# Chain of three attention layers and an up-down filtered leaky activation

A Trainium2 kernel in raw Bass, and a series of changes to it. Each change is traced through the code, then its result is given.

The kernel runs 16 images of 256 channels by 32 × 32 positions through three attention layers and a last stage that upsamples, applies a leaky activation and downsamples. Channels lie on partitions as two tiles of 128, and a loop over periods overlaps three images, named `b`, `i` and `j`, in one instruction stream per engine. In the last stage the Tensor engine writes products to banks 6 and 7 of `ps`, and the Vector engine brings them back to SBUF with 32 × 32 block transposes in `wide_turned`, `short_turned` and `result3`; the products of `tall` are instead read by the Scalar engine's Relu and by `leaky`. Many SBUF buffers overlay earlier ones: `zs` and `d1` lie on `k2`, `u1` on `qe`, and the buffers from `qT0` to `region_end` lie on the closed scope of `hi1` and `lo1`. Apart from the set-up signals, hand-overs between engines are ordered by counting semaphores whose targets grow with the image number.

## The inputs

The reference program's inputs, by name, type and shape:

~~~text
x: float32 [16, 256, 32, 32]
L0_conv_Wq: float32 [128, 256]
L0_conv_bq: float32 [128]
L0_conv_Wk: float32 [128, 256]
L0_conv_bk: float32 [128]
L0_conv_Wv: float32 [128, 256]
L0_conv_bv: float32 [128]
L0_conv_Wr: float32 [256, 128]
L0_conv_br: float32 [256]
L0_conv_gamma: float32 [256]
L0_conv_beta: float32 [256]
L0_conv_running_mean: float32 [256]
L0_conv_running_var: float32 [256]
L1_conv_gn_scale: float32 [256]
L1_conv_gn_bias: float32 [256]
L1_conv_w_qkv: float32 [768, 256]
L1_conv_b_qkv: float32 [768]
L1_conv_w_proj: float32 [256, 256]
L1_conv_b_proj: float32 [256]
L2_conv_norm1_w: float32 [256]
L2_conv_norm1_b: float32 [256]
L2_conv_kv_w: float32 [512, 256]
L2_conv_kv_b: float32 [512]
L2_conv_norm2_w: float32 [256]
L2_conv_norm2_b: float32 [256]
L2_conv_out_w: float32 [256, 256]
L2_conv_out_b: float32 [256]
L3_conv_bias: float32 [256]
L3_conv_up_filter: float32 [12]
L3_conv_down_filter: float32 [12]
~~~

## The kernel

This version passes the check below. Parts that the changes do not touch are left out, as marked.

~~~python
from contextlib import ExitStack
import concourse.bass as bass
from concourse import mybir
ALU = mybir.AluOpType
ACT = mybir.ActivationFunctionType
AX_X = mybir.AxisListType.X
F32 = mybir.dt.float32
F32R = mybir.dt.float32r
B, C, H, W = 16, 256, 32, 32
P = 128
CT = C // P
N = H * W
HALF = N // 2
NT = N // P
CR = C // 2
Q4 = 4
HEADS, DH = 8, 32
GROUPS4 = HEADS // Q4
UNITS = GROUPS4 * 2
STACK = 3 * DH
EPS = 1e-5
UPH = 2 * H
TAPS = 12
ROOT2 = float(2.0 ** 0.5)
SLOPE = 0.2
VEC = {}
# ... lines 27 to 30 left out
NVEC = sum(n for _, n in VEC.values())
LEAD = 2
STEPS = UNITS * NT
SIDE = {
# ... lines 35 to 47 left out
OF_B, OF_J = ("q1", "k1", "v1"), ("l0", "corr", "soft", "av", "wr", "stats1", "norm1", "q0", "k0", "v0")
FIRST = [name for names in SIDE.values() for name in names if name.startswith(OF_J)]
def beside(n, i, j):
    for name in SIDE.get(n, ()):
        if name == "copy_x" or name.startswith(OF_B) or (i is not None and not name.startswith(OF_J)) \
                or (j is not None and name.startswith(OF_J)):
            yield name
START = 1
class Signal:
    def __init__(self, sem, per_image, size=1):
        self.sem, self.per_image, self.size = sem, per_image, size
    def __call__(self, image, k):
        image, away = image if isinstance(image, tuple) else (image, 0)
        return image * (self.per_image * self.size) + ((away * self.per_image + k) * self.size + START)
def number(image):
    return image[0] + image[1] if isinstance(image, tuple) else image
def chain_kernel(nc, x, weights, vectors, rows, filters, consts, out):
    with ExitStack() as ctx:
        def sb(name, shape, dt=F32, over=None):
            return (over or ctx).enter_context(nc.sbuf_tensor(name, shape, dt))
        looped = []
        def signal(name, per_image, size=1):
            made = Signal(ctx.enter_context(nc.semaphore(name)), per_image, size)
            if per_image:
                looped.append(made)
            return made
        ps = ctx.enter_context(nc.psum_tensor("ps", [P, 8, HALF], F32))
        wq0 = sb("wq0", [P, CT, 3 * CR])
        wr0 = sb("wr0", [P, C])
        wqk1 = sb("wqk1", [P, CT, 4 * P])
        wv1 = sb("wv1", [P, CT, C])
        wp1 = sb("wp1", [P, CT, C])
        wkv2 = sb("wkv2", [P, CT, 2 * C])
        wo2 = sb("wo2", [P, CT, C])
        vec = sb("vec", [P, NVEC])
        rowc = sb("rowc", [P, 3 * C])
        ident = sb("ident", [P, P])
        avg8 = sb("avg8", [P, P])
        avg16 = sb("avg16", [P, P])
        up_m = sb("up_m", [P, P])
        dn_m = sb("dn_m", [P, UPH])
        inv0 = sb("inv0", [P, CT])
        add0 = sb("add0", [P, CT])
        minus_half = sb("minus_half", [P, CT])
        b_z = sb("b_z", [P, CT])
        xb = sb("xb", [P, CT, N])
        xa = sb("xa", [P, CT, N])
        st6 = sb("st6", [P, 3, CT, 2, 6])
        mv = sb("mv", [P, 3, CT, 2])
        sq = sb("sq", [P, 3, CT])
        gm = sb("gm", [P, 3, CT, 2])
        gsq = sb("gsq", [P, 3, CT])
        gve = sb("gve", [P, 3, CT])
        rstd = sb("rstd", [P, 3, CT])
        ga = sb("ga", [P, 3, CT])
        gma = sb("gma", [P, 3, CT])
        gb = sb("gb", [P, 3, CT])
        pick = sb("pick", [8 * Q4, 4, P])
        spare = sb("spare", [P, 1])
        xn1 = sb("xn1", [P, CT, N])
        ks = sb("ks", [P, HEADS, N], F32R)
        qs = sb("qs", [P, UNITS, Q4, HALF], F32R)
        vo = sb("vo", [P, NT, HEADS, DH])
        mxh = sb("mxh", [P, 4 * Q4, 2])
        sumh = sb("sumh", [P, 2, 4 * Q4, 2])
        apart = sb("apart", [P, 4 * Q4, 2])
        rsum = sb("rsum", [P, 4 * Q4])
        stat = sb("stat", [P, 2, 4 * Q4])
        mrow = sb("mrow", [4 * Q4, P], F32R)
        srow = sb("srow", [8 * Q4, P])
        prob = sb("prob", [P, 2, Q4, HALF])
        recs = sb("recs", [P, HALF])
        att1 = sb("att1", [P, GROUPS4, N])
        with ExitStack() as own:
            hi1 = sb("hi1", [P, 2, N], F32R, over=own)
            lo1 = sb("lo1", [P, 2, N], F32R, over=own)
        qT0 = sb("qT0", [P, H, 32])
        kT0 = sb("kT0", [P, H, 32])
        vT0 = sb("vT0", [P, W, 32])
        mx0 = sb("mx0", [P, 32])
        sum0 = sb("sum0", [P, 32])
        cmx = sb("cmx", [P, C])
        ctx2 = sb("ctx2", [P, CT, C])
        sb("region_end", [P, 192])
        slots0 = xn1
        e0, pT0 = (slots0[:, m, :].rearrange("p (c n) -> p c n", n=32) for m in range(2))
        y0 = e0
        yc0 = qT0
        xn2 = sb("xn2", [P, CT, N])
        o3 = xn2
        rmx = sb("rmx", [P, NT])
        qsum = sb("qsum", [P, NT])
        qrec = sb("qrec", [P, NT])
        cmc = sb("cmc", [P, CT])
        crec = sb("crec", [P, CT])
        with ExitStack() as own:
            u2 = sb("u2", [P, 2, 2, 2, HALF], over=own)
        k2 = sb("k2", [P, NT, C])
        qe = sb("qe", [P, NT, C])
        with ExitStack() as own:
            v2 = sb("v2", [P, NT, C + 1], over=own)
        t1 = sb("t1", [P, CT, N])
        sb("v2_end", [P, NT])
        qc = k2[:, :, :].rearrange("p t c -> p (t c)").rearrange("p (a n) -> p a n", a=CT)
        o2 = qe[:, :, :].rearrange("p t c -> p (t c)").rearrange("p (a n) -> p a n", a=CT)
        zs = qc
        d1 = qc
        u1 = o2
        def v(name, i=0):
            at = VEC[name][0]
            return vec[:, at + i:at + i + 1]
        def vv(name):
            at, n = VEC[name]
            return vec[:, at:at + n]
        def both(at=6):
            return ps[:, at:at + 2, :].rearrange("p a n -> p (a n)")
        def gn_ps(n):
            return ps[:, 7 if n == 2 else 6, 0:2 * CT].rearrange("p (c s) -> p c s", s=2)
        consts_in = signal("consts_in", 0)
        prep_v = signal("prep_v", 0)
        prep_p = signal("prep_p", 0)
        x_in = signal("x_in", 2, 16)
        xa_in = signal("xa_in", 1, 16)
        l0_mm = signal("l0_mm", 3)
        l0_sb = signal("l0_sb", 3)
        tr0 = signal("tr0", 3)
        corr0 = signal("corr0", 1)
        mx0_ok = signal("mx0_ok", 1)
        sub0 = signal("sub0", 1)
        exp0 = signal("exp0", 1)
        pT0_ok = signal("pT0_ok", 1)
        sum0_ok = signal("sum0_ok", 2)
        av0 = signal("av0", 1)
        y0_ok = signal("y0_ok", 1)
        yc0_ok = signal("yc0_ok", 1)
        wr_mm = signal("wr_mm", 2)
        res0 = signal("res0", 2)
        x1_ok = signal("x1_ok", 2)
        gn_v = [signal(f"gn_v{n}", 12) for n in range(3)]
        gn_mm = [signal(f"gn_mm{n}", 1) for n in range(3)]
        gn_p = [signal(f"gn_p{n}", 1) for n in range(3)]
        xn1_ok = signal("xn1_ok", 2)
        qk1_mm = signal("qk1_mm", 8)
        hi1_ok = signal("hi1_ok", 8)
        lo1_ok = signal("lo1_ok", 8)
        stack_ok = [signal(f"stack_ok{g}", 6 * Q4, 16) for g in range(GROUPS4)]
        v1_mm = signal("v1_mm", 2)
        v1_ok = signal("v1_ok", 4)
# ... lines 196 to 243 left out
        hd_mm = signal("hd_mm", 4)
        d1_ok = signal("d1_ok", 4)
        wd_mm = signal("wd_mm", 2)
        o3_ok = signal("o3_ok", 2)
        stored = signal("stored", 2, 16)
        loads = [(wq0, weights["wq0"]), (wr0, weights["wr0"]), (wqk1, weights["wqk1"]), (wv1, weights["wv1"]),
                 (wp1, weights["wp1"]), (wkv2, weights["wkv2"]), (wo2, weights["wo2"]), (vec, vectors),
                 (rowc, rows), (ident, consts["ident"]), (avg8, consts["avg8"]), (avg16, consts["avg16"]),
                 (pick, consts["pick"]),
                 (up_m, filters["up_m"]), (dn_m, filters["dn_m"])]
        PREP_V = 4
        PREP_P = 5
        MAX_BANKS = (2, 3, 5)
# ... lines 257 to 270 left out
        def spread_bank(t):
            return MAX_BANKS[(Q4 * NT * ((t + 1) % UNITS) + 2) % 3]
        def turn_at(n):
            return (n - 1) // NT + 1 if n % NT == NT - LEAD else None
# ... lines 275 to 281 left out
            def load(j):
                for ct in range(CT):
                    sp.dma_start(xb[:, ct, :], x[number(j), ct * P:(ct + 1) * P, :]).then_inc(x_in.sem, 16)
# ... lines 285 to 307 left out
            def rows_in(b, u):
                sp.wait_ge(row_ok.sem, row_ok(b, 2 * u + 1))
                sp.dma_start(qs[STACK:STACK + 1, u % UNITS, :, :].bitcast(F32), mrow[:, :].bitcast(F32))\
                    .then_inc(row_in.sem, 16)
            def store(i, ct):
                sp.wait_ge(o3_ok.sem, o3_ok(i, ct + 1))
                sp.dma_start(out[number(i), ct * P:(ct + 1) * P, :], o3[:, ct, :]).then_inc(stored.sem, 16)
            def side(name, b, i, j):
                if name == "copy_x":
                    copy_x(b, i, j)
                elif name in ("q1", "k1"):
                    stack(b, i, 1, int(name == "k1"))
                elif name in ("q0", "k0"):
                    stack(j, b, 0, int(name == "k0"))
                elif name in ("wd0", "wd1"):
                    store(i, int(name[2]))
            def first():
                load(0)
                for name in FIRST:
                    side(name, None, None, 0)
                rows_in(0, 0)
# ... lines 329 to 336 left out
            def last(i):
                for names in SIDE.values():
                    for name in names:
                        if not name.startswith(OF_B + OF_J) and name != "copy_x":
                            side(name, None, i, None)
# ... lines 342 to 355 left out
            def side(name, b, i, j):
                if name in ("norm1a", "norm2a", "norm3a"):
                    n = int(name[4]) - 1
                    pool.wait_ge(gn_v[n].sem, gn_v[n](j if n == 0 else i, 9))
                    pool.tensor_tensor(rstd[:, n, :], gve[:, n, :], minus_half[:, :], ALU.pow).then_inc(gn_p[n].sem, 1)
            def first():
                for name in FIRST:
                    side(name, None, None, 0)
            def period(b, i, j):
                for n in range(STEPS):
                    b, i, j = copied(pool, n, b, i, j)
                    for name in [*beside(2 * n, i, j), *beside(2 * n + 1, i, j)]:
                        side(name, b, i, j)
            def last(i):
                for names in SIDE.values():
                    for name in names:
                        if not name.startswith(OF_B + OF_J):
                            side(name, None, i, None)
            periods(pool, first, period, last)
        @block.vector
        def _(dve):
# ... lines 377 to 379 left out
            def prepared(ins):
                nonlocal done
                done += 1
                ins.then_inc(prep_v.sem, 1)
# ... lines 384 to 397 left out
                def step(ins):
                    nonlocal k
                    k += 1
                    ins.then_inc(gn_v[n].sem, 1)
                def last():
                    dve.wait_ge(gn_v[n].sem, gn_v[n](i, k))
                return step, last
            def stats(n, i, src, ct):
                step, last = stepper(n, i, ct)
                for half in range(2):
                    ins = dve.bn_stats(st6[:, n, ct, half, :], src[:, ct, half * HALF:(half + 1) * HALF])
                step(ins)
                if ct < CT - 1:
# ... lines 411 to 438 left out
            def apply_norm(n, dst, src, ok):
                for ct in range(CT):
                    dve.tensor_scalar(dst[:, ct, :], src[:, ct, :], ga[:, n, ct:ct + 1], gb[:, n, ct:ct + 1],
                                      ALU.mult, ALU.add).then_inc(ok.sem, 1)
            def turn(j, m):
                dst, pattern = ((qT0, "p (h w) -> p h w"), (kT0, "p (h w) -> p h w"), (vT0, "p (h w) -> p w h"))[m]
                dve.wait_ge(l0_sb.sem, l0_sb(j, m + 1))
                dve.transpose(dst[:, :, :], slots0[:, m % 2, :].rearrange(pattern, h=H)).then_inc(tr0.sem, 1)
# ... lines 447 to 454 left out
            def weights0(j):
                dve.wait_ge(exp0.sem, exp0(j, 1))
                dve.transpose(pT0, e0).then_inc(pT0_ok.sem, 1)
                dve.tensor_reduce(sum0[:, :], e0, AX_X, ALU.add).then_inc(sum0_ok.sem, 1)
                dve.wait_ge(sum0_ok.sem, sum0_ok(j, 1))
                dve.reciprocal(sum0[:, :], sum0[:, :]).then_inc(sum0_ok.sem, 1)
# ... lines 461 to 468 left out
            def residual0(j, ct):
                dve.wait_ge(wr_mm.sem, wr_mm(j, ct + 1))
                dve.scalar_tensor_tensor(out=xb[:, ct, :], in0=both(), scalar=inv0[:, ct:ct + 1], in1=xb[:, ct, :],
                                         op0=ALU.mult, op1=ALU.add).then_inc(res0.sem, 1)
                dve.wait_ge(res0.sem, res0(j, ct + 1))
                dve.tensor_scalar(xb[:, ct, :], xb[:, ct, :], add0[:, ct:ct + 1], None, ALU.add).then_inc(x1_ok.sem, 1)
            def low(b, g, part):
                k = 2 * g + part
                for hf in range(2):
                    at = slice(hf * HALF, (hf + 1) * HALF)
                    dve.wait_ge(hi1_ok.sem, hi1_ok(b, 2 * k + hf + 1))
                    dve.scalar_tensor_tensor(out=lo1[:, part, at], in0=ps[:, 6 + hf, :], scalar=v("b_qk", k),
# ... lines 481 to 512 left out
            def rows_turned(b, t):
                dve.wait_ge(row_mm.sem, row_mm(b, t + 1))
                dve.wait_ge(row_in.sem, row_in(b, t))
                dve.tensor_copy(mrow[:, :], ps[0:4 * Q4, spread_bank(t), 0:P]).then_inc(row_ok.sem, 1)
                dve.tensor_copy(srow[:, :], ps[0:8 * Q4, spread_bank(t), 0:P]).then_inc(row_ok.sem, 1)
            def reciprocals_in(b, u):
                dve.wait_ge(spread_mm.sem, spread_mm(b, u + 1))
                dve.wait_ge(att_ok.sem, att_ok(b, u))
                dve.tensor_copy(recs[:, :], ps[:, spread_bank(u + 1), :]).then_inc(spread_ok.sem, 1)
            def normalise(b, u):
                g, th = u // 2, u % 2
                dve.wait_ge(av_mm.sem, av_mm(b, (u + 1) * NT))
                dve.wait_ge(spread_ok.sem, spread_ok(b, u + 1))
                dve.tensor_tensor(att1[:, g, th * HALF:(th + 1) * HALF], ps[:, 4, :], recs[:, :],
                                  ALU.mult).then_inc(att_ok.sem, 1)
            def residual1(i, ct):
                dve.wait_ge(proj_mm.sem, proj_mm(i, ct + 1))
                dve.wait_ge(xa_in.sem, xa_in(i, 1))
                dve.scalar_tensor_tensor(out=xa[:, ct, :], in0=both(), scalar=v("b_proj", ct), in1=xa[:, ct, :],
                                         op0=ALU.add, op1=ALU.add).then_inc(x2_ok.sem, 1)
            def kv_in(i, m):
                if m == 0:
                    dve.memset(v2[:, :, C:C + 1], 1.0).then_inc(ones2.sem, 1)
                for t in (2 * m, 2 * m + 1):
                    dve.wait_ge(kv_mm.sem, kv_mm(i, t + 1))
                    dve.tensor_tensor(k2[:, t, :], ps[:, 6 + t % 2, 0:C], rowc[:, C:2 * C], ALU.add).then_inc(kv_ok.sem, 1)
                    dve.tensor_tensor(v2[:, t, 0:C], ps[:, 6 + t % 2, C:2 * C], rowc[:, 2 * C:3 * C],
                                      ALU.add).then_inc(kv_ok.sem, 1)
            def k_maxima(i, b, m):
                if m == 0:
                    dve.wait_ge(kv_ok.sem, kv_ok(i, 2 * NT))
                    if b is not None:
                        dve.wait_ge(stack_ok[1].sem, stack_ok[1](b, 6 * Q4))
                dve.tensor_reduce(cmx[:, m * P:(m + 1) * P], k2[:, :, m * P:(m + 1) * P].rearrange("p t d -> p d t"),
                                  AX_X, ALU.max).then_inc(cmx_ok.sem, 1)
            def q_maxima(m):
                at = slice(4 * m, 4 * m + 4)
                dve.tensor_reduce(rmx[:, at], k2[:, at, :], AX_X, ALU.max, negate=True).then_inc(rmx_ok.sem, 1)
            def k_maxima_joined(i):
                dve.wait_ge(cmt_mm.sem, cmt_mm(i, 1))
                dve.tensor_reduce(cmc[:, :], ps[:, 6, 0:C].rearrange("p (a n) -> p a n", a=CT), AX_X, ALU.max)\
                    .then_inc(cmc_ok.sem, 1)
            def spread_in(i):
                dve.wait_ge(cmb_mm.sem, cmb_mm(i, 1))
                dve.tensor_copy(cmx[:, :], ps[:, 7, 0:C]).then_inc(cmb_ok.sem, 1)
            def k_less_max(i, m):
                at = slice(4 * m, 4 * m + 4)
                dve.wait_ge(cmb_ok.sem, cmb_ok(i, 1))
                dve.wait_ge(qe_ok.sem, qe_ok(i, 4 * m + 4))
                dve.tensor_tensor(k2[:, at, :], k2[:, at, :], cmx[:, :].unsqueeze(1).to_broadcast([P, 4, C]),
                                  ALU.subtract).then_inc(ksub.sem, 1)
            def q_normalise(i):
                dve.wait_ge(qe_ok.sem, qe_ok(i, NT))
                dve.reciprocal(qrec[:, :], qsum[:, :]).then_inc(qrec_ok.sem, 1)
                dve.wait_ge(qrec_ok.sem, qrec_ok(i, 1))
                for t in range(NT):
                    dve.tensor_scalar(qe[:, t, :], qe[:, t, :], qrec[:, t:t + 1], float(C) ** -0.5,
                                      ALU.mult, ALU.mult).then_inc(qn_ok.sem, 1)
            def context_in(i, ct):
                dve.wait_ge(ctx_mm.sem, ctx_mm(i, ct + 1))
                dve.reciprocal(crec[:, ct:ct + 1], ps[:, 6 + ct, C:C + 1]).then_inc(crec_ok.sem, 1)
                dve.wait_ge(crec_ok.sem, crec_ok(i, ct + 1))
                dve.tensor_scalar(ctx2[:, ct, :], ps[:, 6 + ct, 0:C], crec[:, ct:ct + 1], None,
                                  ALU.mult).then_inc(ctx_ok.sem, 1)
            def q_turned(i, m):
                for hf in range(2):
                    dve.wait_ge(qt_mm.sem, qt_mm(i, 2 * m + hf + 1))
                    dve.tensor_copy(qc[:, m, hf * HALF:(hf + 1) * HALF], ps[:, 6 + hf, :]).then_inc(qc_ok.sem, 1)
            def z_in(i, ct):
                dve.wait_ge(z_mm.sem, z_mm(i, ct + 1))
                dve.scalar_tensor_tensor(out=zs[:, ct, :], in0=both(), scalar=b_z[:, ct:ct + 1], in1=xn2[:, ct, :],
                                         op0=ALU.add, op1=ALU.add).then_inc(zs_ok.sem, 1)
                dve.wait_ge(zs_ok.sem, zs_ok(i, ct + 1))
                dve.transpose(t1[:, ct, :].rearrange("p (c h) -> p h c", h=H),
                              zs[:, ct, :].rearrange("p (h w) -> p h w", w=W)).then_inc(t1_ok.sem, 1)
            def wide_turned(i, ct, half):
                dve.wait_ge(wu_mm.sem, wu_mm(i, 2 * ct + half + 1))
                dve.transpose(u1[:, half, :].rearrange("p (c w) -> p c w", w=W),
                              both().rearrange("p (c h) -> p c h", h=H)).then_inc(u1_ok.sem, 1)
            def leaky(i, ct, q):
                dve.wait_ge(relu_ok.sem, relu_ok(i, 4 * ct + q + 1))
                tile = u2[:, q // 2, q % 2, :, :].rearrange("p a n -> p (a n)")
                dve.scalar_tensor_tensor(out=tile, in0=both(), scalar=SLOPE, in1=tile,
                                         op0=ALU.mult, op1=ALU.add).then_inc(u2_ok.sem, 1)
            def short_turned(i, ct, half):
                dve.wait_ge(hd_mm.sem, hd_mm(i, 2 * ct + half + 1))
                for p in range(2):
                    ins = dve.transpose(d1[:, p, :].rearrange("p (h c) -> p c h", h=H)[:, 16 * half:16 * half + 16, :],
                                        ps[:, 6 + p, :].rearrange("p (c w) -> p c w", w=W))
                ins.then_inc(d1_ok.sem, 1)
            def result3(i, ct):
                dve.wait_ge(wd_mm.sem, wd_mm(i, ct + 1))
                dve.transpose(o3[:, ct, :].rearrange("p (h w) -> p h w", w=W),
                              both().rearrange("p (h c) -> p h c", h=H)).then_inc(o3_ok.sem, 1)
            def side(name, b, i, j):
                digit = int(name[-1]) if name[-1].isdigit() else None
                if name in ("l0q", "l0k", "l0v"):
                    turn(j, "qkv".index(name[2]))
                elif name == "soft0":
                    less_max(j)
                elif name == "soft2":
                    weights0(j)
                elif name == "av3":
                    result0(j)
                elif name in ("wr0", "wr1"):
                    residual0(j, digit)
                elif name in ("stats1a", "stats1b"):
                    ct = "ab".index(name[-1])
                    dve.wait_ge(x1_ok.sem, x1_ok(j, ct + 1))
                    stats(0, j, xb, ct)
                elif name == "norm1a":
                    variances(0, j)
                elif name == "norm1b":
                    factors(0, j, "gn1_scale", "gn1_bias")
                    if b is not None:
                        dve.wait_ge(v1_mm.sem, v1_mm(b, 2))
                    apply_norm(0, xn1, xb, xn1_ok)
                elif name in ("q0", "k0"):
                    low(j, 0, int(name == "k0"))
                elif name in ("q1", "k1"):
                    low(b, 1, int(name == "k1"))
                elif name == "v0":
                    values_in(j, 0)
                elif name == "v1":
                    values_in(b, 1)
                elif name in ("proj0", "proj1"):
                    residual1(i, digit)
                elif name in ("stats2a", "stats2b"):
                    ct = "ab".index(name[-1])
                    dve.wait_ge(x2_ok.sem, x2_ok(i, ct + 1))
                    stats(1, i, xa, ct)
                elif name == "norm2a":
                    variances(1, i)
                elif name == "norm2b":
                    factors(1, i, "gn2_scale", "gn2_bias")
                    dve.wait_ge(stored.sem, stored(i, 0))
                    apply_norm(1, xn2, xa, xn2_ok)
                elif name.startswith("kv"):
                    kv_in(i, digit)
                elif name in ("kmax0", "kmax1"):
                    k_maxima(i, b, digit)
                elif name in ("rmax0", "rmax1"):
                    q_maxima(digit)
                elif name == "kmaxT":
                    k_maxima_joined(i)
                elif name == "spread":
                    spread_in(i)
                elif name in ("ksub0", "ksub1"):
                    k_less_max(i, digit)
                elif name == "qn":
                    q_normalise(i)
                elif name in ("context0", "context1"):
                    context_in(i, digit)
                elif name in ("qT0", "qT1"):
# ... lines 667 to 720 left out
            def last(i):
                normalise(i, UNITS - 1)
                for names in SIDE.values():
                    for name in names:
                        if not name.startswith(OF_B + OF_J):
                            side(name, None, i, None)
            periods(dve, first, period, last)
        @block.scalar
        def _(act):
# ... lines 730 to 749 left out
            def halves(b, t):
                act.wait_ge(join_v.sem, join_v(b, 2 * t + 2))
                act.activation(apart[:, :, :], apart[:, :, :], ACT.Exp).then_inc(apart_ok.sem, 1)
            def qkv0(j, b, m):
# ... lines 754 to 756 left out
                if m == 2:
                    act.wait_ge(tr0.sem, tr0(j, 1))
                act.activation(slots0[:, m % 2, :], both(), ACT.Identity, bias=v(("bq", "bk", "bv")[m]))\
                    .then_inc(l0_sb.sem, 1)
            def high(b, g, part):
                k = 2 * g + part
                for hf in range(2):
                    act.wait_ge(qk1_mm.sem, qk1_mm(b, 2 * k + hf + 1))
                    if g == 1 and hf == 0:
                        act.wait_ge(stack_ok[0].sem, stack_ok[0](b, 6 * Q4))
                    act.activation(hi1[:, part, hf * HALF:(hf + 1) * HALF], ps[:, 6 + hf, :], ACT.Identity,
                                   bias=v("b_qk", k)).then_inc(hi1_ok.sem, 1)
            def side(name, b, i, j):
                digit = int(name[-1]) if name[-1].isdigit() else None
                if name in ("l0q", "l0k", "l0v"):
                    qkv0(j, b, "qkv".index(name[2]))
                elif name == "soft1":
                    act.wait_ge(sub0.sem, sub0(j, 1))
                    act.activation(e0, e0, ACT.Exp).then_inc(exp0.sem, 1)
                elif name in ("q0", "k0"):
                    high(j, 0, int(name == "k0"))
                elif name in ("q1", "k1"):
                    high(b, 1, int(name == "k1"))
                elif name in ("qe0", "qe1"):
                    act.wait_ge(rmx_ok.sem, rmx_ok(i, digit + 1))
                    for t in range(4 * digit, 4 * digit + 4):
                        act.activation(qe[:, t, :], k2[:, t, :], ACT.Exp, bias=rmx[:, t:t + 1],
                                       accum_out=qsum[:, t:t + 1]).then_inc(qe_ok.sem, 1)
                elif name in ("kexp0", "kexp1"):
                    at = slice(4 * digit, 4 * digit + 4)
                    act.wait_ge(ksub.sem, ksub(i, digit + 1))
                    act.activation(k2[:, at, :], k2[:, at, :], ACT.Exp).then_inc(ke_ok.sem, 1)
                elif name in ("o20", "o21"):
                    act.wait_ge(o2_mm.sem, o2_mm(i, digit + 1))
                    act.activation(o2[:, digit, :], both(), ACT.Copy).then_inc(o2_ok.sem, 1)
                elif name == "gelu":
                    act.wait_ge(gn_v[2].sem, gn_v[2](i, 12))
                    for ct in range(CT):
                        act.activation(o2[:, ct, :], o2[:, ct, :], ACT.Gelu, bias=gb[:, 2, ct:ct + 1],
                                       scale=ga[:, 2, ct:ct + 1]).then_inc(g2_ok.sem, 1)
                elif name.startswith("hu"):
                    ct, q = int(name[2]), digit
                    act.wait_ge(hu_mm.sem, hu_mm(i, 4 * ct + q + 1))
                    act.activation(u2[:, q // 2, q % 2, :, :].rearrange("p a n -> p (a n)"), both(), ACT.Relu,
                                   scale=1.0 - SLOPE).then_inc(relu_ok.sem, 1)
            def first():
# ... lines 803 to 824 left out
            def last(i):
                for names in SIDE.values():
                    for name in names:
                        if not name.startswith(OF_B + OF_J):
                            side(name, None, i, None)
            periods(act, first, period, last)
        @block.tensor
        def _(pe):
# ... lines 833 to 835 left out
            def product(dst, pairs):
                for n, (lhsT, rhs) in enumerate(pairs):
                    ins = pe.matmul(dst, lhsT, rhs, start=(n == 0), stop=(n == len(pairs) - 1))
                return ins
            def both_halves(weights, src, signal):
                for hf in range(2):
                    ins = product(ps[:, 6 + hf, :], [(w, s[:, hf * HALF:(hf + 1) * HALF]) for w, s in zip(weights, src)])
                ins.then_inc(signal.sem, 1)
            def channel_tiles(t):
                return [t[:, ct, :] for ct in range(CT)]
            def average(n, i, matrix):
                pe.wait_ge(gn_v[n].sem, gn_v[n](i, 5))
                pe.matmul(gn_ps(n), matrix[:, :], mv[:, n, :, :], start=True, stop=True).then_inc(gn_mm[n].sem, 1)
# ... lines 849 to 860 left out
            def max_products(b, m, pair, i=None):
# ... lines 862 to 865 left out
                for e in range(2):
# ... lines 867 to 873 left out
                    pe.matmul(ps[:, MAX_BANKS[k % 3], :], qs[0:STACK, u, head, (s // 2) * P:(s // 2 + 1) * P],
                              ks[0:STACK, (u // 2) * Q4 + head, e * HALF:(e + 1) * HALF],
                              start=True, stop=True).then_inc(max_mm.sem, 1)
            def turn(b, t, joined=True):
# ... lines 878 to 885 left out
            def spread(b, t):
                pe.wait_ge(row_ok.sem, row_ok(b, 2 * t + 2))
                for a in range(4):
                    ins = pe.matmul(ps[:, spread_bank(t), a * P:(a + 1) * P], pick[:, a, :], srow[:, :],
                                    start=True, stop=True)
                ins.then_inc(spread_mm.sem, 1)
# ... lines 892 to 912 left out
            def one_column(bank):
                pe.matmul(ps[:, bank, 0:1], ident[:, :], ident[:, 0:1], start=True, stop=True)
# ... lines 915 to 948 left out
            def qk1(b, i, g, part):
# ... lines 950 to 958 left out
                for hf in range(2):
                    if part == 1:
                        pe.wait_ge(lo1_ok.sem, lo1_ok(b, 2 * (k - 1) + hf + 1))
                    if part == 1 and hf == 1 and g == 0 and i is not None:
                        pe.wait_ge(gn_v[2].sem, gn_v[2](i, 6))
                    product(ps[:, 6 + hf, :], [(wqk1[:, kt, k * P:(k + 1) * P], xn1[:, kt, hf * HALF:(hf + 1) * HALF])
                                               for kt in range(CT)]).then_inc(qk1_mm.sem, 1)
            def v1(b, i, g):
# ... lines 967 to 984 left out
            def kv(i, m):
                if m == 0:
                    pe.wait_ge(xn2_ok.sem, xn2_ok(i, 2))
                for t in (2 * m, 2 * m + 1):
                    if t >= 2:
                        pe.wait_ge(kv_ok.sem, kv_ok(i, 2 * (t - 1)))
                    product(ps[:, 6 + t % 2, :],
                            [(xn2[:, kt, t * P:(t + 1) * P], wkv2[:, kt, :]) for kt in range(CT)]).then_inc(kv_mm.sem, 1)
            def maxima_turned(i):
                pe.wait_ge(cmx_ok.sem, cmx_ok(i, CT))
                for ct in range(CT):
                    ins = pe.transpose(ps[:, 6, ct * P:(ct + 1) * P], cmx[:, ct * P:(ct + 1) * P], ident[:, :])
                ins.then_inc(cmt_mm.sem, 1)
            def maxima_spread(i):
                pe.wait_ge(cmc_ok.sem, cmc_ok(i, 1))
                for ct in range(CT):
                    ins = pe.matmul(ps[:, 7, ct * P:(ct + 1) * P], cmc[:, ct:ct + 1].to_broadcast([P, P]),
                                    ident[:, :], start=True, stop=True)
                ins.then_inc(cmb_mm.sem, 1)
            def context(i, j, ct):
                if ct == 0:
                    pe.wait_ge(ke_ok.sem, ke_ok(i, 2))
                    if j is not None:
                        pe.wait_ge(sub0.sem, sub0(j, 1))
                product(ps[:, 6 + ct, 0:C + 1],
                        [(k2[:, t, ct * P:(ct + 1) * P], v2[:, t, :]) for t in range(NT)]).then_inc(ctx_mm.sem, 1)
            def q_turned(i, j, m):
                if m == 0:
                    pe.wait_ge(qn_ok.sem, qn_ok(i, NT))
                    if j is not None:
                        pe.wait_ge(y0_ok.sem, y0_ok(j, 1))
                    else:
                        pe.wait_ge(ctx_ok.sem, ctx_ok(i, CT))
                for hf in range(2):
                    if m == 1:
                        pe.wait_ge(qc_ok.sem, qc_ok(i, 1 + hf))
                    for t in range(4):
                        ins = pe.transpose(ps[:, 6 + hf, t * P:(t + 1) * P], qe[:, 4 * hf + t, m * P:(m + 1) * P],
                                           ident[:, :])
                    ins.then_inc(qt_mm.sem, 1)
            def o2_product(i, j, ct):
                if ct == 0:
                    pe.wait_ge(qc_ok.sem, qc_ok(i, 4))
                    if j is not None:
                        pe.wait_ge(res0.sem, res0(j, 2))
                else:
                    pe.wait_ge(o2_ok.sem, o2_ok(i, 1))
                both_halves([ctx2[:, kt, ct * P:(ct + 1) * P] for kt in range(CT)], channel_tiles(qc), o2_mm)
            def z_product(i, j, ct):
                if ct == 0:
                    pe.wait_ge(g2_ok.sem, g2_ok(i, 2))
                    if j is not None:
                        pe.wait_ge(v1_ok.sem, v1_ok(j, 2))
                else:
                    pe.wait_ge(zs_ok.sem, zs_ok(i, 1))
                both_halves([wo2[:, kt, ct * P:(ct + 1) * P] for kt in range(CT)], channel_tiles(o2), z_mm)
            def wide(i, ct, half):
                if half == 1:
                    pe.wait_ge(u1_ok.sem, u1_ok(i, 2 * ct + 1))
                elif ct == 1:
                    pe.wait_ge(o3_ok.sem, o3_ok(i, 1))
                else:
                    pe.wait_ge(t1_ok.sem, t1_ok(i, CT))
                for p in range(2):
                    rows = slice(64 * p, 64 * p + 64)
                    ins = pe.matmul(ps[:, 6 + p, :], up_m[rows, :],
                                    t1[rows, ct, half * HALF:(half + 1) * HALF],
                                    start=True, stop=True)
                ins.then_inc(wu_mm.sem, 1)
            def tall(i, ct, q):
                if q == 0:
                    pe.wait_ge(u1_ok.sem, u1_ok(i, 2 * ct + 2))
                else:
                    pe.wait_ge(u2_ok.sem, u2_ok(i, 4 * ct + q))
                for g in range(2):
                    rows = slice(64 * g, 64 * g + 64)
                    ins = pe.matmul(ps[:, 6 + g, :], up_m[rows, :], u1[rows, q // 2, (q % 2) * HALF:(q % 2 + 1) * HALF],
                                    start=True, stop=True)
                ins.then_inc(hu_mm.sem, 1)
            def short(i, ct, half):
                if half == 0:
                    pe.wait_ge(u2_ok.sem, u2_ok(i, 4 * ct + 4))
                else:
                    pe.wait_ge(d1_ok.sem, d1_ok(i, 2 * ct + 1))
                for p in range(2):
                    for g in range(2):
                        ins = pe.matmul(ps[64 * g:64 * g + 64, 6 + p, :], dn_m[:, :], u2[:, half, p, g, :],
                                        start=True, stop=True)
                ins.then_inc(hd_mm.sem, 1)
            def narrow(i, ct):
                pe.wait_ge(d1_ok.sem, d1_ok(i, 2 * ct + 2))
                for hh in range(2):
                    for p in range(2):
                        ins = pe.matmul(ps[64 * p:64 * p + 64, 6 + hh, :], dn_m[:, :],
                                        d1[:, p, hh * HALF:(hh + 1) * HALF],
                                        start=True, stop=True)
                ins.then_inc(wd_mm.sem, 1)
            def side(name, b, i, j):
                digit = int(name[-1]) if name[-1].isdigit() else None
                if name in ("l0q", "l0k", "l0v"):
                    qkv0(b, i, j, "qkv".index(name[2]))
                elif name.startswith("corr"):
                    scores0(i, j, digit)
                elif name.startswith("av"):
                    values0(i, j, digit)
                elif name in ("wr0", "wr1"):
                    wr(i, j, digit)
                elif name == "norm1a":
                    if i is not None:
                        pe.wait_ge(o2_ok.sem, o2_ok(i, 2))
                    average(0, j, avg8)
                elif name in ("q0", "k0"):
                    qk1(j, i, 0, int(name == "k0"))
                elif name in ("q1", "k1"):
                    qk1(b, i, 1, int(name == "k1"))
                elif name == "v0":
                    v1(j, i, 0)
                elif name == "v1":
                    v1(b, i, 1)
                elif name in ("proj0", "proj1"):
                    proj(b, i, digit)
                elif name == "norm2a":
                    if b is not None:
                        pe.wait_ge(v1_ok.sem, v1_ok(b, 4))
                    average(1, i, avg16)
                elif name == "norm3a":
                    if j is not None:
                        pe.wait_ge(lo1_ok.sem, lo1_ok(j, 2))
                    average(2, i, avg16)
                elif name.startswith("kv"):
                    kv(i, digit)
                elif name == "kmaxT":
                    maxima_turned(i)
                elif name == "spread":
                    maxima_spread(i)
                elif name in ("context0", "context1"):
                    context(i, j, digit)
                elif name in ("qT0", "qT1"):
                    q_turned(i, j, digit)
                elif name in ("o20", "o21"):
                    o2_product(i, j, digit)
                elif name.startswith("z"):
                    z_product(i, j, digit)
                elif name.startswith("wu"):
                    wide(i, int(name[2]), digit)
                elif name.startswith("hu"):
                    tall(i, int(name[2]), digit)
                elif name.startswith("hd"):
                    short(i, int(name[2]), digit)
                elif name.startswith("wd"):
                    narrow(i, digit)
            def first():
                for name in FIRST:
                    side(name, None, None, 0)
                for m in range(NT):
                    max_products(0, m, 0)
                    max_products(0, m, 1)
                turn(0, 0)
                pe.wait_ge(row_ok.sem, row_ok(0, 2))
# ... lines 1144 to 1166 left out
            def last(i):
                values(i, STEPS - 1)
                for names in SIDE.values():
                    for name in names:
                        if not name.startswith(OF_B + OF_J):
                            side(name, None, i, None)
            periods(pe, first, period, last)
def kernel(x, **w):
# ... lines 1175 to 1177 left out
    def tiles(a):
        a = np.asarray(a)
        return np.ascontiguousarray(a.reshape(-1, P, a.shape[-1]).transpose(1, 0, 2))
    def toeplitz(taps, index):
        padded = np.concatenate([np.asarray(taps)[::-1], np.zeros(1, np.float32)])
        return padded[np.where((index >= 0) & (index < TAPS), index, TAPS)]
# ... lines 1184 to 1204 left out
    row = np.concatenate([b_qkv[:, :, 2].reshape(-1), a[L2 + "kv_b"]])
    arrays["rows"] = np.ascontiguousarray(np.broadcast_to(row, (P, row.size)))
    wide = toeplitz(a[L3 + "up_filter"], 2 * np.arange(W)[:, None] - np.arange(UPH)[None] + 6)
    arrays["up_m"] = np.zeros((2, 2, W, 2, UPH), np.float32)
# ... lines 1209 to 1223 left out
    ap = {k: nc.dram_tensor("in_" + k, t.shape, mybir.dt.from_np(t.dtype), kind="ExternalInput").ap()
          for k, t in arrays.items()}
    out = nc.dram_tensor("out", (B, C, N), F32, kind="ExternalOutput").ap()
    chain_kernel(nc, ap["x"], ap, ap["vectors"], ap["rows"], ap, ap, out)
    got = run_bass_kernel_spmd(nc, [{"in_" + k: t for k, t in arrays.items()}], core_ids=[0])
    return got.results[0]["out"].reshape(B, C, H, W)
~~~

## The check

Each version is built for the chip and then run in the instruction-level simulator with its race detector on. The run must end, and the outputs must be finite and agree with the reference within bounds. A version can fail by a data race (a PSUM bank conflict among them), a semaphore race, a deadlock, NaN or inf, wrong values, a read of memory that it has not written, or a refusal by the build. The simulator fills memory that was never written with NaN and refuses most reads of bytes that still belong to an earlier tile.

## Change 1, to the kernel above

~~~diff
--- before.py
+++ after.py
@@ -583,7 +583,7 @@
                 dve.scalar_tensor_tensor(out=zs[:, ct, :], in0=both(), scalar=b_z[:, ct:ct + 1], in1=xn2[:, ct, :],
                                          op0=ALU.add, op1=ALU.add).then_inc(zs_ok.sem, 1)
                 dve.wait_ge(zs_ok.sem, zs_ok(i, ct + 1))
-                dve.transpose(t1[:, ct, :].rearrange("p (c h) -> p h c", h=H),
+                dve.transpose(t1[:, ct, :].rearrange("p (h c) -> p h c", h=H),
                               zs[:, ct, :].rearrange("p (h w) -> p h w", w=W)).then_inc(t1_ok.sem, 1)
             def wide_turned(i, ct, half):
                 dve.wait_ge(wu_mm.sem, wu_mm(i, 2 * ct + half + 1))
@@ -596,10 +596,8 @@
                                          op0=ALU.mult, op1=ALU.add).then_inc(u2_ok.sem, 1)
             def short_turned(i, ct, half):
                 dve.wait_ge(hd_mm.sem, hd_mm(i, 2 * ct + half + 1))
-                for p in range(2):
-                    ins = dve.transpose(d1[:, p, :].rearrange("p (h c) -> p c h", h=H)[:, 16 * half:16 * half + 16, :],
-                                        ps[:, 6 + p, :].rearrange("p (c w) -> p c w", w=W))
-                ins.then_inc(d1_ok.sem, 1)
+                dve.transpose(d1[:, half, :].rearrange("p (c h) -> p c h", h=H),
+                              both().rearrange("p (c w) -> p c w", w=W)).then_inc(d1_ok.sem, 1)
             def result3(i, ct):
                 dve.wait_ge(wd_mm.sem, wd_mm(i, ct + 1))
                 dve.transpose(o3[:, ct, :].rearrange("p (h w) -> p h w", w=W),
@@ -1048,7 +1046,7 @@
                 for p in range(2):
                     rows = slice(64 * p, 64 * p + 64)
                     ins = pe.matmul(ps[:, 6 + p, :], up_m[rows, :],
-                                    t1[rows, ct, half * HALF:(half + 1) * HALF],
+                                    t1[rows, ct, :].rearrange("p (h c) -> p c h", h=H)[:, 16 * half:16 * half + 16, :],
                                     start=True, stop=True)
                 ins.then_inc(wu_mm.sem, 1)
             def tall(i, ct, q):
@@ -1076,7 +1074,7 @@
                 for hh in range(2):
                     for p in range(2):
                         ins = pe.matmul(ps[64 * p:64 * p + 64, 6 + hh, :], dn_m[:, :],
-                                        d1[:, p, hh * HALF:(hh + 1) * HALF],
+                                        d1[:, :, p * HALF:(p + 1) * HALF].rearrange("q a (c h) -> q h a c", h=H)[:, 16 * hh:16 * hh + 16, :, :],
                                         start=True, stop=True)
                 ins.then_inc(wd_mm.sem, 1)
             def side(name, b, i, j):
~~~

The change stores `t1` as (h c) and `d1` as (half, c, h), merges the two transposes of `short_turned` into one, and has `wide` and `narrow` read both buffers through rearranged views. Two things are to be checked: whether the view of `d1` in `narrow` streams columns in the (h, c) order that `result3` unpacks, and whether the view of `t1` in `wide` streams the (c, h) order that `wide_turned` unpacks.

`short` fills bank `6 + p` from `u2[:, half, p, g, :]`, 16 channels by 32 columns, so `both()` viewed as `"p (c w) -> p c w"` lists channel 16p + c'. The merged transpose stores row h of it at column (16p + c')·32 + h of `d1[:, half, :]`. In `narrow`, `p * HALF:(p + 1) * HALF` keeps bank p's 16 channels, a is the half, and the cut view gives 16 × 2 × 16 = 512 columns ordered by h, then 16a + c'. `result3` unpacks 32 channels per row, which is that order. Each call raises `d1_ok` once, so the wait for `2 * ct + 2` covers both halves. The next channel tile's transpose waits for `hd_mm` of matmuls queued behind `narrow`, since that tile's first `wide` waits for `o3_ok(i, 1)`, and the Trainium skill's "TensorE: Matmul & The Clock Gate" states that matmuls complete in program order.

`z_in` stores channel c of row h at column 32h + c. The view in `wide` streams c from `16 * half` for 16 channels, each with 32 rows: 512 columns per bank in (c, h) order. `wide_turned` reads `"p (c h) -> p c h"`, 16 channels from each bank, so the orders agree.

Verdict: it passes the check.

Result: the version passed the check.

## Change 2, on top of change 1

~~~diff
--- before.py
+++ after.py
@@ -128,7 +128,7 @@
         sum0 = sb("sum0", [P, 32])
         cmx = sb("cmx", [P, C])
         ctx2 = sb("ctx2", [P, CT, C])
-        sb("region_end", [P, 192])
+        sb("region_end", [P, 64])
         slots0 = xn1
         e0, pT0 = (slots0[:, m, :].rearrange("p (c n) -> p c n", n=32) for m in range(2))
         y0 = e0
~~~

The change shrinks the padding tile `region_end` from 192 to 64 columns, so `xn2` and every tile allocated after it start 128 columns earlier. Two things are to be checked: whether any bytes that `xn2` shares with `lo1` have their accesses ordered by semaphores and are never live for both, and whether the later overlays, `u2` with `k2` and `qe`, and `v2` with `t1`, keep their relative extents.

`hi1` and `lo1` take 2048 columns each inside `with ExitStack() as own:`, which closes before `qT0` is allocated. Counted from `hi1`'s start, `lo1` covers columns 2048 to 4095, and `qT0` to `ctx2` reuse 3 × 1024 + 32 + 32 + 256 + 512 = 3904. With 64 more, `xn2` starts at 3968, so `xn2[:, 0, 0:128]` lies on `lo1[:, 1, 896:1024]`.

In `norm2b` the Vector engine waits for `stored(i, 0)`, which counts output stores, and then writes `xn2`. The printed wait for image b's transfers out of these bytes is `stack_ok[1](b, 6 * Q4)`, 24 transfers of 16, in `k_maxima`. It stands behind `kv_ok(i, 2 * NT)`, and `kv` first waits for `xn2_ok(i, 2)`, so it comes only after both writes of `xn2`. A transfer of `k1` can still be reading `lo1` when `xn2` is written.

The later overlays shift together: `u2` is 4096 columns on 2048 + 2048, and `v2` is 2056 on 2048 + 8. The fault is the unordered write of `xn2` over `lo1`, a data race.

Verdict: it fails with a data race.

Result: the version failed with a data race.

~~~text
RaceCondition: Single-core race (core 0)
WRITE(xn2) without proper synchronization with prior op READ(lo1) that updates stack_ok1 to 625, but this WRITE only waited on stack_ok1 >= 385. The prior op is SDMA packets on HWDGE queue of SP (qSPDynamicHW) engines 0,1,2,3,4,5,6,7,8,9,10,11,12,13,14,15 (#111 on engine 0).
Prior Instruction I-294 :  SP DMACopy out=[dt.float32@ks_set+528384:[[8192, 32], [1, 1024]]] in=[dt.float32@lo1_set+1024:[[2048, 32], [1, 1024]]] queue=qSPDynamicHW mode=Copy oob_is_err=True cce_op=AluOpType.bypass single_packet=False ant_dge_precooked=False  update:S[stack_ok1]+=16
[cut]
~~~

## Change 3, on top of change 1

~~~diff
--- before.py
+++ after.py
@@ -1074,7 +1074,7 @@
                 for hh in range(2):
                     for p in range(2):
                         ins = pe.matmul(ps[64 * p:64 * p + 64, 6 + hh, :], dn_m[:, :],
-                                        d1[:, :, p * HALF:(p + 1) * HALF].rearrange("q a (c h) -> q h a c", h=H)[:, 16 * hh:16 * hh + 16, :, :],
+                                        d1[:, p, hh * HALF:(hh + 1) * HALF],
                                         start=True, stop=True)
                 ins.then_inc(wd_mm.sem, 1)
             def side(name, b, i, j):
~~~

The change makes `narrow` read `d1` as the contiguous slice `d1[:, p, hh * HALF:(hh + 1) * HALF]` instead of through the rearranged four-dimensional view. Two things are to be checked: whether the wait on `d1_ok` in `narrow` covers every element of `d1` that the slice reads, and whether the slice holds, in `result3`'s (h, c) order, the columns that `short_turned` stored for that `p` and `hh`.

`short_turned` fills `d1[:, half, :]`, 1024 columns, with one transpose and raises `d1_ok` once per half. `narrow` waits for `d1_ok(i, 2 * ct + 2)`, so both planes are complete before any slice of them is read. The slice stays inside those planes, so the first place holds.

In the version it starts from, plane `half` of `d1` holds, at column (16p + c')·32 + h, row h of the channel that bank `6 + p` delivered. The new slice `d1[:, p, hh * HALF:(hh + 1) * HALF]` uses p to pick the half and hh to pick the bank. For `p = 0`, `hh = 1` it reads half 0 of bank 7's channels, which belong to p = 1, and writes the product to partitions 0 to 63.

The column order is wrong too. For `p = 0`, `hh = 0`, column 1 holds channel 0, row 1, while `result3` unpacks `"p (h c) -> p h c"` and takes it as row 0, channel 1. Channels and rows land in the wrong positions of `o3`, and the stored values are wrong.

Verdict: it gives wrong values.

Result: the version gave wrong values.

~~~text
output 0 (16, 256, 32, 32): relative error 1.253e+00 (under 2e-2 is asked for); farthest at (15, 74, 4, 3): 8.314866065979004 for -0.4209902286529541
~~~

## Change 4, on top of change 1

~~~diff
--- before.py
+++ after.py
@@ -583,7 +583,7 @@
                 dve.scalar_tensor_tensor(out=zs[:, ct, :], in0=both(), scalar=b_z[:, ct:ct + 1], in1=xn2[:, ct, :],
                                          op0=ALU.add, op1=ALU.add).then_inc(zs_ok.sem, 1)
                 dve.wait_ge(zs_ok.sem, zs_ok(i, ct + 1))
-                dve.transpose(t1[:, ct, :].rearrange("p (h c) -> p h c", h=H),
+                dve.transpose(t1[:, ct, :].rearrange("p (c h) -> p h c", h=H),
                               zs[:, ct, :].rearrange("p (h w) -> p h w", w=W)).then_inc(t1_ok.sem, 1)
             def wide_turned(i, ct, half):
                 dve.wait_ge(wu_mm.sem, wu_mm(i, 2 * ct + half + 1))
@@ -1046,7 +1046,7 @@
                 for p in range(2):
                     rows = slice(64 * p, 64 * p + 64)
                     ins = pe.matmul(ps[:, 6 + p, :], up_m[rows, :],
-                                    t1[rows, ct, :].rearrange("p (h c) -> p c h", h=H)[:, 16 * half:16 * half + 16, :],
+                                    t1[rows, ct, half * HALF:(half + 1) * HALF],
                                     start=True, stop=True)
                 ins.then_inc(wu_mm.sem, 1)
             def tall(i, ct, q):
~~~

The change returns `t1` to (c h) order in `z_in` and has `wide` read it as a contiguous half again, while the single transpose in `short_turned` and the `d1` view in `narrow` stay. Two things are to be checked: whether each half of `t1` read by `wide` holds the columns that `wide_turned` unpacks, and whether `short_turned` and `narrow` agree on `d1` independently of `t1`'s layout.

The transpose in `z_in` now writes through `"p (c h) -> p h c"`, so channel c of row h stands at column 32c + h of `t1[:, ct, :]`. The slice `half * HALF:(half + 1) * HALF` is 512 columns, channels 16·half to 16·half + 15 with 32 rows each. `wide` puts partitions 0 to 63 in bank 6 and 64 to 127 in bank 7, and `wide_turned` unpacks both banks as `"p (c h) -> p c h"`, 16 channels of 32 rows per bank. One instruction per channel tile raises `t1_ok`, and the first `wide` waits for `t1_ok(i, CT)`, so both tiles are written before they are read.

`short_turned` reads `both()` and writes `d1`; neither it nor `narrow` touches `t1`. Channel c' of bank p goes to column (16p + c')·32 + h of plane `half`. `narrow` takes `p * HALF:(p + 1) * HALF` of both planes and streams h, then a, then c: 16 × 2 × 16 = 512 columns with channel 16a + c' inside each row. Since `wide` chose channels 16·half + c' for each half, a restores them, and `result3` unpacks that (h, c) order.

Verdict: it passes the check.

Result: the version passed the check.
